# A change to a kernel

A Trainium2 kernel in raw Bass. Each change is traced through the code before it is run; then its result is given, and at the end why.

## The inputs

From the reference program:

~~~python
kernel_name = 'mk_adaln_d2_jaxref_r8_8c3f34'
~~~

The reference program's inputs, by name, type and shape:

~~~text
L0_attn_x: float32 [1, 2048, 128]
L0_attn_Wq: float32 [128, 128]
L0_attn_bq: float32 [128]
L0_attn_Wk: float32 [128, 128]
L0_attn_bk: float32 [128]
L0_attn_Wv: float32 [128, 128]
L0_attn_bv: float32 [128]
L0_ffn_cn_w1: float32 [128, 128]
L0_ffn_cn_b1: float32 [128]
L0_ffn_cn_w2: float32 [128, 64]
L0_ffn_cn_b2: float32 [64]
L0_ffn_cn_w3: float32 [64, 32]
L0_ffn_cn_b3: float32 [32]
L0_ffn_cn_w4: float32 [32, 1]
L0_ffn_cn_b4: float32 [1]
L0_ffn_gc_w1: float32 [128, 64]
L0_ffn_gc_b1: float32 [64]
L0_ffn_gc_w2: float32 [64, 32]
L0_ffn_gc_b2: float32 [32]
L0_ffn_gc_w3: float32 [32, 1]
L0_ffn_gc_b3: float32 [1]
L0_ffn_adaptive_range: float32 [1]
L0_c: float32 [1, 128]
L0_wmod: float32 [128, 768]
L1_attn_W_qkv: float32 [128, 384]
L1_attn_b_qkv: float32 [384]
L1_attn_W_proj: float32 [128, 128]
L1_attn_b_proj: float32 [128]
L1_ffn_w_router: float32 [8, 128]
L1_ffn_w_fc: float32 [8, 64, 128]
L1_ffn_w_proj: float32 [8, 128, 64]
L1_c: float32 [1, 128]
L1_wmod: float32 [128, 768]
~~~

## The kernel

This version passes the check below. Parts that the changes do not touch are left out, as marked.

~~~python
from contextlib import ExitStack
import concourse.bass as bass
from concourse import mybir
P = 128
C = 512
TPC = C // P
ALU = mybir.AluOpType
ACT = mybir.ActivationFunctionType
AX = mybir.AxisListType
F32 = mybir.dt.float32
BF16 = mybir.dt.bfloat16
LN_EPS = 1e-5
GATE_FLOOR = 0.25
MASKED = -1e30
CYCLES = 3
HEAD_DIM_L1 = 8
EXPERTS = 8
# ... lines 18 to 21 left out
def build(nc, x, Wq, bq, Wk, bk, Wv, bv, cn_w1, cn_b1, cn_w2, cn_b2, cn_w3, cn_b3, cn_w4, cn_b4,
          gc_w1, gc_b1, gc_w2, gc_b2, gc_w3, gc_b3, adaptive_range, c0, wmod0,
          W_qkv, b_qkv, W_proj, b_proj, w_router, w_fc, w_proj, c1, wmod1, out):
    _, S, D = x.shape
    T = S // P
    G = S // C
    H2, H3 = cn_w2.shape[1], cn_w3.shape[1]
# ... lines 29 to 31 left out
    with ExitStack() as ctx:
# ... lines 33 to 40 left out
        hT = ybuf[:, 1, :]
        kT = ybuf[:, 2, :]
        qT = sb("qT", [P, S])
        v = sb("v", [P, T, D])
        ident = sb("ident", [P, P])
# ... lines 46 to 79 left out
        g1s = sb("g1s", [P, H2])
        g2s = sb("g2s", [H2, H3])
        g3s = sb("g3s", [H3, 1])
        g3b = sb("g3b", [H3, P])
# ... lines 84 to 88 left out
        gb1s = sb("gb1s", [H2, 1])
        gb2s = sb("gb2s", [H3, 1])
        gb3s = sb("gb3s", [P, 1])
        gb3h = sb("gb3h", [P, 1])
# ... lines 93 to 95 left out
        ctx_mean = sb("ctx_mean", [P, 1])
        g_a1 = sb("g_a1", [H2, 1])
        g_a2 = sb("g_a2", [H3, 1])
        g_th = sb("g_th", [P, 1])
# ... lines 100 to 104 left out
        bqkv1 = sb("bqkv1", [P, 3])
        bv1_b = sb("bv1_b", [P, P])
        wproj1 = sb("wproj1", [P, P])
        bproj_row = sb("bproj_row", [P, P])
        wvT1 = sb("wvT1", [P, P])
        wvp1 = sb("wvp1", [P, P])
# ... lines 111 to 114 left out
        wrT = sb("wrT", [P, EXPERTS])
# ... lines 116 to 120 left out
        mv = sb("mv", [P, 4 * T, 2])
        veps = sb("veps", [P, 4 * T])
        rstd = sb("rstd", [P, 4 * T])
        nrm = sb("nrm", [P, G, TPC, P])
        probs = sb("probs", [P, 2, S])
        pT = sb("pT", [P, 4, TPC, P])
# ... lines 127 to 131 left out
        scores = sb("scores", [P, 2, S])
# ... lines 133 to 135 left out
        mult = sb("mult", [P, S], BF16)
        edge_bias = sb("edge_bias", [P, 2])
        qbuf = sb("qbuf", [P, 2, P])
# ... lines 139 to 142 left out
        attended = sb("attended", [P, TPC, D])
        vT = qT
        q1T = qT
# ... lines 146 to 151 left out
        a3 = sb("a3", [2 * H3, 2, C])
        warm = sb("warm", [P, 1])
        lg = sb("lg", [P, T, EXPERTS])
        lgmax = sb("lgmax", [P, T])
        ranked = sb("ranked", [P, T, EXPERTS])
# ... lines 157 to 173 stand in the diff
        ld_bias0 = sem("ld_bias0")
        ld_c = sem("ld_c")
# ... lines 176 to 191 left out
        wv1T_ready = sem("wv1T_ready")
        wmoe_ready = sem("wmoe_ready")
        wvp_psum = sem("wvp_psum")
        wvp_ready = sem("wvp_ready")
        dve_chain = sem("dve_chain")
# ... lines 197 to 204 left out
        lnT_psum = sem("lnT_psum")
        lnT_ready = sem("lnT_ready")
        kv_psum = sem("kv_psum")
        kv_ready = sem("kv_ready")
# ... lines 209 to 215 left out
        attn_added = sem("attn_added")
# ... lines 217 to 223 left out
        th_ready = [sem(f"th_ready{r}") for r in range(2)]
        y_ready = [sem(f"y_ready{r}") for r in range(2)]
        tw_psum = sem("tw_psum")
        tw_ready = sem("tw_ready")
        ctx_ready = sem("ctx_ready")
        gc_psum = sem("gc_psum")
        gc_ready = sem("gc_ready")
        gain_ready = sem("gain_ready")
        ffnT_psum = sem("ffnT_psum")
        q1_ready = sem("q1_ready")
        bn_done = sem("bn_done")
        s1_psum = sem("s1_psum")
        s1_ready = sem("s1_ready")
        signs_ready = sem("signs_ready")
        bands_done = sem("bands_done")
        exp1_done = sem("exp1_done")
        p1T_psum = sem("p1T_psum")
        p1T_ready = sem("p1T_ready")
        attn1_psum = sem("attn1_psum")
        attn1_added = sem("attn1_added")
# ... lines 244 to 247 left out
        fc_psum = sem("fc_psum")
        mask_psum = sem("mask_psum")
        relu_ready = sem("relu_ready")
# ... lines 251 to 258 left out
            return sum(nchunks(j) for j in range(i))
        def width(i, c):
# ... lines 261 to 272 stand in the diff
        OUT_BANK = (4, 7)
        PICK_BANK = (5, 0)
# ... lines 275 to 279 left out
        QKV_JOBS = 4 * G
# ... lines 281 to 334 left out
        def _(pool):
# ... lines 336 to 351 left out
            def ln_rstd(ph, g):
# ... lines 353 to 355 left out
                pool.tensor_scalar(veps[:, s], mv[:, s, 1], LN_EPS, None, ALU.add).then_inc(pool_chain, 1)
                pool.wait_ge(pool_chain, n + (3 if ph == 0 else 4))
                pool.tensor_tensor(rstd[:, s], veps[:, s], neghalf[:, :], ALU.pow).then_inc(rstd_ready, 1)
# ... lines 359 to 375 left out
            for g in range(G):
                pool.wait_ge(norm_ready, g + 1)
                pool.tensor_tensor(xres[:, g * TPC:(g + 1) * TPC, :], xres[:, g * TPC:(g + 1) * TPC, :],
                                   add0_row[:, :].unsqueeze(1).to_broadcast([P, TPC, P]),
                                   ALU.add).then_inc(res_biased, 1)
            for g in range(G):
                ln_rstd(1, g)
            for g in range(G):
                ln_rstd(2, g)
# ... lines 385 to 391 stand in the diff
                pool.wait_ge(stats_ready, g + (3 * G + 1))
                pool.tensor_tensor(veps[:, s], mv[:, s, 1], epsilon[:, :], ALU.add).then_inc(pool_chain, 1)
                pool.wait_ge(pool_chain, g + (3 * G + 4))
                pool.tensor_tensor(rstd[:, s], veps[:, s], neghalf[:, :], ALU.pow).then_inc(rstd_ready, 1)
                pool.tensor_copy(xres[:, bass.ds(g * TPC, TPC), :], attended[:, :, :]).then_inc(res_biased, 1)
            pool.wait_ge(kv_ready, 3)
# ... lines 398 to 400 left out
            for g in range(G):
                pool.wait_ge(norm_ready, 2 * G + g + 1)
                pool.tensor_tensor(xres[:, g * TPC:(g + 1) * TPC, :], xres[:, g * TPC:(g + 1) * TPC, :],
                                   add1_row[:, :].unsqueeze(1).to_broadcast([P, TPC, P]),
# ... lines 405 to 411 stand in the diff
                    next_query(g * TPC + (t + 5), (t + 1) % 2)
# ... lines 413 to 418 left out
        def _(act):
# ... lines 420 to 427 left out
            nc.scalar.activation(tanh_c[:, :], c_col[:, :], ACT.Tanh, scale=0.5).then_inc(tanh_c_ready, 1)
            act.wait_ge(w0T_psum, 1)
            nc.scalar.activation(wqkvT0[:, 0:2, :], bank[0].rearrange("p (n e) -> p n e", n=4)[:, 0:2, :],
                                 ACT.Copy).then_inc(w0T_ready, 1)
            def affine(dst, g, src, layer, shift, scale):
                return nc.scalar.activation(dst[:, g * C:(g + 1) * C], src, ACT.Identity,
                                            bias=modc[:, layer, shift:shift + 1],
                                            scale=modp[:, layer, scale:scale + 1])
            def fetch_side(j):
                act.wait_ge(side_psum, j + 1)
                g, what, src = j // 4, j % 4, side_bank(j)
                if j >= QKV_JOBS:
                    ins = affine(yT, j - QKV_JOBS, src, 0, 3, 4)
                elif what == 0:
                    ins = affine(hT, g, src, 0, 0, 1)
                elif what == 3:
                    ins = nc.scalar.activation(v[:, g * TPC:(g + 1) * TPC, :],
                                               src.rearrange("p (t e) -> p t e", t=TPC), ACT.Copy)
                elif what == 1:
                    ins = nc.scalar.activation(qT[:, g * C:(g + 1) * C], src, ACT.Identity,
                                               bias=bq0_scaled[:, :], scale=SCALE0)
                else:
                    ins = nc.scalar.activation(kT[:, g * C:(g + 1) * C], src, ACT.Identity, bias=bqk0[:, 1:2])
# ... lines 451 to 454 left out
            def exp_tile(i):
# ... lines 456 to 458 left out
                for c in range(nchunks(i)):
                    w = width(i, c)
                    nc.scalar.activation(probs0[i % 3][:, c * C:c * C + w],
                                         bank[(first_chunk(i) + c) % SRING][:, 0:w], ACT.Exp,
                                         bias=negmax[:, i:i + 1],
# ... lines 464 to 477 left out
            def fetch_twisted(k):
                act.wait_ge(tw_psum, k + 1)
                nc.scalar.activation(vT[:, k * C:(k + 1) * C], bank[TWIST_BANK[k]], ACT.Copy).then_inc(tw_ready, 1)
# ... lines 481 to 484 left out
            def gelu2(r, cyc):
                act.wait_ge(h2_psum[r], cyc + 1)
                nc.scalar.activation(a2[:, r, :], bank[4 + r], ACT.Gelu, bias=cb2[:, :]).then_inc(h2_ready[r], 1)
            def gelu3(r, cyc):
                act.wait_ge(h3_psum[r], cyc + 1)
                nc.scalar.activation(a3[:, r, :], bank[4 + r][0:2 * H3, :], ACT.Gelu, bias=cb3[:, :])\
                  .then_inc(h3_ready[r], 1)
            def tanh_z(r, cyc):
                for u in range(2):
# ... lines 494 to 515 stand in the diff
                tanh_z(1, cyc)
                gelu3(0, cyc)
                tanh_z(0, cyc)
            with act.Fori(0, CYCLES - 1) as cyc:
# ... lines 520 to 522 left out
                gelu2(1, cyc + 1)
# ... lines 524 to 576 stand in the diff
                act.wait_ge(bands_done, j + 1)
                nc.scalar.activation(probs[:, u, :], probs[:, u, :], ACT.Exp, bias=negmax1[:, u:u + 1],
# ... lines 579 to 599 stand in the diff
                    attend_act(pair * 2 + u, u, True)
# ... lines 601 to 627 stand in the diff
            square(G * TPC - 1)
        @block.vector
        def _(dve):
            links = [0]
            def link(ins):
                links[0] += 1
                ins.then_inc(dve_chain, 1)
                dve.wait_ge(dve_chain, links[0])
            def nrm_free(n):
# ... lines 637 to 640 left out
                else:
                    dve.wait_ge(lnT_psum, n - 2 * G + 1)
# ... lines 643 to 746 left out
            for i in range(T):
# ... lines 748 to 761 left out
                if i == T - 2:
                    context_part(2)
                if i == T - 1:
                    dve.wait_ge(w1T_psum, 1)
                    nc.vector.tensor_copy(wvT1[:, :], bank[2][:, 0:P]).then_inc(wv1T_ready, 1)
                    nc.vector.tensor_copy(wrT[:, :], bank[2][:, P:P + EXPERTS])
                if i >= TPC and i % TPC == 0:
                    ln_norm(G + i // TPC - 1, i // TPC - 1)
                dve.wait_ge(exp_done, first_chunk(i + 1))
                if n > 1:
                    link(nc.vector.reduce_sum(rsum[:, i:i + 1], rs[:, i, 0:n], AX.X))
                link(nc.vector.reciprocal(rinv[:, i:i + 1], rsum[:, i:i + 1] if n > 1 else rs[:, i, 0:1]))
                dve.wait_ge(attn_psum, i + 1)
                dve.wait_ge(res_biased, i // TPC + 1)
                nc.vector.scalar_tensor_tensor(out=xres[:, i, :], in0=bank[7][:, 0:P], scalar=rinv[:, i:i + 1],
                                               in1=xres[:, i, :], op0=ALU.mult, op1=ALU.add).then_inc(attn_added, 1)
                if i % TPC == TPC - 1:
                    dve.wait_ge(attn_added, i + 1)
# ... lines 780 to 786 left out
            nc.vector.tensor_scalar(ctx_mean[:, :], ctx_sum[:, :], 1.0 / S, None, ALU.mult).then_inc(ctx_ready, 1)
            dve.wait_ge(wvp_psum, 1)
# ... lines 789 to 792 left out
            dve.wait_ge(gc_ready, 3)
# ... lines 794 to 797 left out
            dve.wait_ge(tw_ready, G)
            def coupling(r, u, cyc):
                dve.wait_ge(th_ready[r], cyc * 2 + (u + 1))
                nc.vector.tensor_scalar(cpl[:, r, u, :], th[:, r, u, :], cpl_b[:, :], cpl_a[:, :],
                                        ALU.mult, ALU.add).then_inc(dve_chain, 1)
# ... lines 803 to 831 left out
            def last_gain(g):
# ... lines 833 to 835 left out
                dve.wait_ge(dve_chain, links[0])
                ins = nc.vector.tensor_tensor(gain[:, r, u, :], cpl[:, r, u, :], vT[:, g * C:(g + 1) * C], ALU.mult)
                if g < 2:
                    link(ins)
                    ys = yT_last[:, g * C:(g + 1) * C]
                    ins = nc.vector.tensor_tensor(ys, ys, gain[:, r, u, :], ALU.add)
                ins.then_inc(gain_ready, 1)
# ... lines 843 to 858 left out
            def lower_bands(u, a, b):
                for k in range(2):
                    last = nc.vector.tensor_scalar(band[:, k, a:b], scores[:, u, a:b], BAND_EDGES[k] / SCALE1,
                                                   BAND_STEPS[k], ALU.is_ge, ALU.mult)
                return last
# ... lines 864 to 875 stand in the diff
                  .then_inc(dve_chain, 1)
                if i is not None:
                    add_attention(i, u, t)
                    dve.wait_ge(attn1_added, i + 1)
                dve.wait_ge(dve_chain, at + 1)
                nc.vector.tensor_tensor(band_sum[:, 0, :], band[:, 0, :], band[:, 1, :], ALU.add)
                if i is not None:
                    nc.vector.bn_stats(st[:, 3 * T + t, :], attended[:, t, :]).then_inc(bn_done, 1)
                dve.wait_ge(dve_chain, at + 2)
                nc.vector.tensor_scalar(band_sum[:, 1, :], band[:, 2, :], BAND_STEPS[2], BAND_BASE,
                                        ALU.mult, ALU.add).then_inc(dve_chain, 1)
                if i is not None:
                    dve.wait_ge(bn_done, i + 1)
                dve.wait_ge(dve_chain, at + 3)
                nc.vector.tensor_tensor(mult[:, :], band_sum[:, 0, :], band_sum[:, 1, :], ALU.add)\
                  .then_inc(dve_chain, 1)
# ... lines 892 to 895 left out
                dve.wait_ge(dve_chain, at + 4)
# ... lines 897 to 899 left out
                nc.vector.tensor_tensor_reduce(out=probs[:, u, :], in0=mult[:, :], in1=s, scale=1.0,
                                               scalar=-3.0e38, op0=ALU.mult, op1=ALU.max,
                                               accum_out=max1[:, u:u + 1]).then_inc(dve_chain, 1)
                dve.wait_ge(dve_chain, at + 5)
                nc.vector.tensor_scalar(negmax1[:, u:u + 1], max1[:, u:u + 1], -BAND_UNIT * SCALE1, None, ALU.mult)\
                  .then_inc(bands_done, 1)
            def add_attention(i, u, t):
                dve.wait_ge(attn1_psum, i + 1)
                nc.vector.scalar_tensor_tensor(out=attended[:, t, :], in0=bank[6][:, 0:P], scalar=rinv1[:, u:u + 1],
                                               in1=xres[:, bass.ds(i, 1), :].rearrange("p a d -> p (a d)"),
                                               op0=ALU.mult, op1=ALU.add).then_inc(attn1_added, 1)
            def last_norm(g):
                dve.wait_ge(rstd_ready, g + (3 * G + 1))
# ... lines 913 to 920 stand in the diff
            bands(1, 1, base + BLINKS)
            dve.wait_ge(res_biased, 2 * G)
            dve.wait_ge(lnT_psum, G)
            with dve.Fori(0, G - 1) as g:
# ... lines 925 to 930 left out
                last_norm(g)
            dve.wait_ge(res_biased, 3 * G - 1)
            dve.wait_ge(norm_ready, 4 * G - 1)
            for t in range(2):
# ... lines 935 to 940 stand in the diff
                link(nc.vector.tensor_copy(lg[:, a:b, :], bank[LOGIT_BANK][:, a * EXPERTS:b * EXPERTS]
                                           .rearrange("p (t e) -> p t e", t=n)))
                link(nc.vector.reduce_max(lgmax[:, a:b], lg[:, a:b, :], AX.X))
                link(nc.vector.tensor_tensor(ranked[:, a:b, :], lg[:, a:b, :],
                                             lgmax[:, a:b].unsqueeze(2).to_broadcast([P, n, EXPERTS]), ALU.is_ge))
                link(nc.vector.tensor_tensor(ranked[:, a:b, :], ranked[:, a:b, :], tie_rank[:, a:b, :], ALU.mult))
                link(nc.vector.reduce_max(best[:, a:b], ranked[:, a:b, :], AX.X))
                nc.vector.tensor_tensor(onehot[:, a:b, :], ranked[:, a:b, :],
                                        best[:, a:b].unsqueeze(2).to_broadcast([P, n, EXPERTS]), ALU.is_equal)\
                  .then_inc(onehot_ready, 1)
            add_attention(T - 2, 0, TPC - 2)
# ... lines 952 to 957 stand in the diff
                last = nc.vector.bn_stats(st[:, 3 * T + t, :], attended[:, t, :])
# ... lines 959 to 963 left out
            def add_experts(g):
                dve.wait_ge(moe_psum, (g + 1) * TPC)
                dve.wait_ge(res_biased, 3 * G)
# ... lines 967 to 986 stand in the diff
            add_experts(G - 1)
        @block.tensor
        def _(pe):
            mm = nc.tensor.matmul
            tr = nc.tensor.transpose
# ... lines 992 to 1005 left out
            def ln_transpose(n, dst):
                pe.wait_ge(norm_ready, n + 1)
                for t in range(TPC):
                    last = tr(dst[:, t * P:(t + 1) * P], nrm[:, n % G, t, :], ident[:, :])
                return last
            def side_job(j):
                if j > 4:
                    pe.wait_ge(side_ready, j)
                g, what, dst = j // 4, j % 4, side_bank(j)
# ... lines 1015 to 1072 left out
            def later_weights():
# ... lines 1074 to 1080 left out
                tr(bank[2][:, P:P + EXPERTS], wr_raw[:, :], ident[0:EXPERTS, 0:EXPERTS]).then_inc(w1T_psum, 1)
# ... lines 1082 to 1103 left out
            def layer1(r, u, cyc):
                k = chunk_of(r, u)
                pe.wait_ge(y_ready[r], cyc * 2 + (u + 1))
                mm(bank[2 * r + u], w1s[:, :],
                   ybuf[:, bass.ds(cyc, 1), k * C:(k + 1) * C].rearrange("p a t -> p (a t)"),
                   start=True, stop=True).then_inc(h1_psum[r], 1)
            def twisted(k):
# ... lines 1111 to 1129 stand in the diff
                    last = mm(bank[4 + r][u * H2:(u + 1) * H2, :], w2s[:, :], a1[:, r, u, :], start=True, stop=True)
                last.then_inc(h2_psum[r], 1)
            def layer3(r, cyc):
                pe.wait_ge(h2_ready[r], cyc + 1)
                mm(bank[4 + r][0:2 * H3, :], w3s[:, :], a2[:, r, :], start=True, stop=True).then_inc(h3_psum[r], 1)
            def layer4(r, cyc):
                pe.wait_ge(h3_ready[r], cyc + 1)
# ... lines 1137 to 1152 stand in the diff
                layer4(1, cyc)
                layer3(0, cyc)
# ... lines 1155 to 1159 left out
            def output(g):
                r, u = 1 - g // 2, g % 2
                pe.wait_ge(gain_ready, g + 1)
                for t in range(TPC):
                    dst = bank[FFN_OUT_BANK[g]][:, t * P:(t + 1) * P]
                    last = mm(dst, yT_last[:, g * C + t * P:g * C + (t + 1) * P], gb0_diag[:, :], start=True, stop=(g < 2))
                    if g >= 2:
                        last = mm(dst, gain[:, r, u, t * P:(t + 1) * P], gb0_diag[:, :], start=False, stop=True)
                last.then_inc(ffnT_psum, 1)
# ... lines 1169 to 1171 left out
            layer3(0, CYCLES - 1)
            layer4(0, CYCLES - 1)
            output(0)
            output(1)
# ... lines 1176 to 1247 stand in the diff
                attend(u, u, first=(u == 0))
            with pe.Fori(1, T // 2 - 2) as pair:
# ... lines 1250 to 1262 stand in the diff
                    k = g * TPC + t
                    last = mm(bank[LOGIT_BANK][:, k * EXPERTS:(k + 1) * EXPERTS], hT[:, k * P:(k + 1) * P], wrT[:, :],
                              start=True, stop=True)
                return last
            def expand(n):
                g, c = n // TPC, n % TPC
# ... lines 1269 to 1274 stand in the diff
                    pe.wait_ge(picked_ready, n - 1)
                mm(bank[PICK_BANK[n % 2]], expert_sel[:, c, :, :].rearrange("p u h -> p (u h)"),
# ... lines 1277 to 1293 left out
            def turn_onehot(h):
                a, b = ONEHOT_PARTS[h]
                pe.wait_ge(onehot_ready, 1 if h < 2 else 2)
# ... lines 1297 to 1326 stand in the diff
            for n in range(N - 3, N):
                contract(n)
# ... lines 1329 to 1349 left out
~~~

## The check

Each version is built for the chip and then run in the instruction-level simulator with its race detector on. The run must end, and the outputs must be finite and agree with the reference within bounds. A version can fail by a data race, a semaphore race, a deadlock, NaN or inf, wrong values, a read of memory that it has not written, or a refusal by the build. The simulator fills memory that was never written with NaN and refuses most reads of bytes that still belong to an earlier tile.

## Change 1, to the kernel above

~~~diff
--- before.py
+++ after.py
@@ -157,17 +157,16 @@
         best = sb("best", [P, T])
         onehot = sb("onehot", [P, T, EXPERTS], BF16)
         ohT = sb("ohT", [EXPERTS, S], BF16)
-        lrelu2 = scores[:, 0, 0:2 * C].rearrange("p (r t) -> p r t", r=2)
-        relu_h = [scores[:, 0, 2 * C:3 * C], scores[:, 0, 3 * C:4 * C], scores[:, 1, 0:C]]
-        picked = scores[:, 1, C:4 * C].rearrange("p (r t) -> p r t", r=3)
+        relu_h = [scores[:, 0, i * C:(i + 1) * C] for i in range(3)]
+        lrelu2 = [scores[:, 0, 3 * C:4 * C], scores[:, 1, 0:C]]
+        picked = [scores[:, 1, i * C:(i + 1) * C] for i in range(1, 4)]
         probs0 = [probs[:, 0, :], probs[:, 1, :], scores[:, 0, :]]
         act2 = probs[:, :, :].rearrange("p b (c t) -> p b c t", c=TPC)
         sc4 = ctx.enter_context(nc.psum_tensor("sc4", [P, 4, C], F32))
-        b4 = ctx.enter_context(nc.psum_tensor("b4", [P, C], F32))
-        b5 = ctx.enter_context(nc.psum_tensor("b5", [P, C], F32))
+        turn2 = ctx.enter_context(nc.psum_tensor("turn2", [P, 2, C], F32))
         b6 = ctx.enter_context(nc.psum_tensor("b6", [P, C], F32))
         b7 = ctx.enter_context(nc.psum_tensor("b7", [P, C], F32))
-        bank = [sc4[:, i, :] for i in range(4)] + [b[:, :] for b in (b4, b5, b6, b7)]
+        bank = [sc4[:, i, :] for i in range(4)] + [turn2[:, i, :] for i in range(2)] + [b6[:, :], b7[:, :]]
         oh_ps = [bank[0].bitcast(BF16), bank[1].bitcast(BF16)]
         ld_x = [sem(f"ld_x{g}") for g in range(G)]
         ld_attn0 = sem("ld_attn0")
@@ -261,12 +260,13 @@
             return min(C, (i + 1) * P - c * C)
         SRING = 4
         REST = ((0, 3), (0, 4), (0, 5), (1, 0), (1, 1), (1, 3), (1, 4))
-        KV_BANKS = (2, 3, 0, 1, 2, 3, 4, 5, 4)
-        KV_JOBS = 2 * G + 1
-        EARLY = (G - 1) * C
-        TWIST_BANK = (6, 0, 1, 7)
+        KV_JOBS = (("k", 0, 2), ("v", 0, 3), ("q", 0, 0), ("k", 1, 1), ("v", 1, 2), ("k", 2, 3), ("k", 3, 4),
+                   ("v", 2, 5), ("v", 3, 4), ("q", 1, 5), ("q", 2, 7), ("q", 3, 4))
+        HALF = 2 * C
+        HALVES = S // HALF
+        TWIST_BANK = (6, 5, 7, 1)
+        CONTEXT_BANK = 7
         FFN_OUT_BANK = (0, 1, 4, 5)
-        TURN_BANK = (4, 5, 7, 4)
         LAST_LN_BANK = [bank[b] for b in (7, 7, 0, 7)]
         LOGIT_BANK = 1
         FC_BANK = (2, 3, 6)
@@ -385,7 +385,7 @@
             def place_query(j, u):
                 pool.tensor_copy(qbuf[:, u, :], q1T[:, bass.ds(j * P, P)]).then_inc(q1_ready, 1)
             def next_query(j, u):
-                pool.wait_ge(s1_psum, (j - 1) * G)
+                pool.wait_ge(s1_psum, (j - 1) * HALVES)
                 place_query(j, u)
             def last_rstd(g):
                 s = slice(3 * T, 3 * T + TPC)
@@ -405,7 +405,7 @@
                                    ALU.add).then_inc(res_biased, 1)
             next_query(2, 0)
             next_query(3, 1)
-            pool.wait_ge(kv_ready, KV_JOBS + G - 1)
+            pool.wait_ge(kv_ready, len(KV_JOBS))
             next_query(4, 0)
             with pool.Fori(0, G - 2) as g:
                 for t in range(TPC):
@@ -494,22 +494,25 @@
                     act.wait_ge(z_psum[r], cyc * 2 + (u + 1))
                     nc.scalar.activation(th[:, r, u, :], bank[(6, 2)[r] + u], ACT.Tanh, bias=cb4h[:, :], scale=0.5)\
                   .then_inc(th_ready[r], 1)
-            for k in range(G - 1):
-                fetch_twisted(k)
+            fetch_twisted(0)
+            fetch_twisted(1)
             gelu1(1, 0, 0)
             gelu1(1, 1, 0)
+            fetch_twisted(2)
             fetch_side(T + 3)
-            fetch_twisted(G - 1)
-            act.wait_ge(gc_psum, 1)
-            nc.scalar.activation(g_a1[:, :], bank[5][0:H2, 0:1], ACT.Gelu, bias=gb1s[:, :]).then_inc(gc_ready, 1)
-            act.wait_ge(gc_psum, 2)
-            nc.scalar.activation(g_a2[:, :], bank[5][0:H3, 0:1], ACT.Gelu, bias=gb2s[:, :]).then_inc(gc_ready, 1)
-            act.wait_ge(gc_psum, 3)
-            nc.scalar.activation(g_th[:, :], bank[5][:, 0:1], ACT.Tanh, bias=gb3h[:, :], scale=0.5)\
-                  .then_inc(gc_ready, 1)
+            fetch_twisted(3)
             gelu1(0, 0, 0)
             gelu2(1, 0)
+            act.wait_ge(gc_psum, 1)
+            nc.scalar.activation(g_a1[:, :], bank[CONTEXT_BANK][0:H2, 0:1], ACT.Gelu, bias=gb1s[:, :])\
+              .then_inc(gc_ready, 1)
             gelu1(0, 1, 0)
+            act.wait_ge(gc_psum, 2)
+            nc.scalar.activation(g_a2[:, :], bank[CONTEXT_BANK][0:H3, 0:1], ACT.Gelu, bias=gb2s[:, :])\
+              .then_inc(gc_ready, 1)
+            act.wait_ge(gc_psum, 3)
+            nc.scalar.activation(g_th[:, :], bank[CONTEXT_BANK][:, 0:1], ACT.Tanh, bias=gb3h[:, :], scale=0.5)\
+              .then_inc(gc_ready, 1)
             def cycle_act(cyc):
                 gelu3(1, cyc)
                 gelu2(0, cyc)
@@ -524,53 +527,48 @@
                 gelu1(0, 1, cyc + 1)
             cycle_act(CYCLES - 1)
             nc.scalar.activation(warm[:, :], ones[:, 0:1], ACT.Exp)
-            def fetch_feature_major(dst, g, src, n):
-                nc.scalar.activation(dst[:, g * C:(g + 1) * C], src, ACT.Identity,
-                                     bias=bqkv1[:, n:n + 1]).then_inc(kv_ready, 1)
-            def fetch_scores(j, u, c):
-                act.wait_ge(s1_psum, j * G + (c + 1))
-                nc.scalar.activation(scores[:, u, c * C:(c + 1) * C], bank[c], ACT.Copy).then_inc(s1_ready, 1)
+            def fetch_scores(j, u, h):
+                act.wait_ge(s1_psum, j * HALVES + (h + 1))
+                nc.scalar.activation(scores[:, u, h * HALF:(h + 1) * HALF], sc4[:, 2 * h:2 * h + 2, :]
+                                     .rearrange("p b t -> p (b t)"), ACT.Copy).then_inc(s1_ready, 1)
             def sign_part(u, edge, a, b):
                 return nc.scalar.activation(sign[:, u, edge, a:b], scores[:, u, a:b], ACT.Sign,
                                             bias=edge_bias[:, edge:edge + 1], scale=SCALE1)
             def first_norm_affine(g):
                 act.wait_ge(lnT_psum, g + 1)
                 affine(hT, g, bank[6 + g % 2], 1, 0, 1).then_inc(lnT_ready, 1)
-            def fetch_keys(g, job):
-                act.wait_ge(kv_psum, job + 1)
-                fetch_feature_major(kT, g, bank[KV_BANKS[job]], 1)
-            def fetch_values(g, job):
-                act.wait_ge(kv_psum, job + 1)
-                nc.scalar.activation(v[:, g * TPC:(g + 1) * TPC, :],
-                                     bank[KV_BANKS[job]].rearrange("p (t e) -> p t e", t=TPC), ACT.Copy)\
-                  .then_inc(kv_ready, 1)
+            def fetch_kv(n):
+                what, g, b = KV_JOBS[n]
+                act.wait_ge(kv_psum, n + 1)
+                if what == "v":
+                    ins = nc.scalar.activation(v[:, g * TPC:(g + 1) * TPC, :],
+                                               bank[b].rearrange("p (t e) -> p t e", t=TPC), ACT.Copy)
+                else:
+                    ins = nc.scalar.activation((q1T if what == "q" else kT)[:, g * C:(g + 1) * C], bank[b],
+                                               ACT.Identity, bias=bqkv1[:, "qk".index(what):"qk".index(what) + 1])
+                ins.then_inc(kv_ready, 1)
             first_norm_affine(0)
-            fetch_keys(0, 0)
-            fetch_values(0, 1)
-            act.wait_ge(kv_psum, 3)
-            fetch_feature_major(q1T, 0, bank[KV_BANKS[2]], 0)
-            for g in range(1, G - 1):
-                first_norm_affine(g)
-                fetch_keys(g, 2 * g + 1)
-                fetch_values(g, 2 * g + 2)
+            for n in range(3):
+                fetch_kv(n)
+            first_norm_affine(1)
+            fetch_kv(3)
+            fetch_kv(4)
+            first_norm_affine(2)
+            fetch_kv(5)
+            first_norm_affine(3)
             fetch_scores(0, 0, 0)
+            fetch_kv(6)
+            act.wait_ge(s1_ready, 1)
+            sign_part(0, 0, 0, HALF)
             fetch_scores(0, 0, 1)
-            first_norm_affine(G - 1)
-            fetch_scores(0, 0, 2)
-            fetch_keys(G - 1, 2 * G - 1)
-            fetch_values(G - 1, 2 * G)
-            act.wait_ge(s1_ready, G - 1)
-            sign_part(0, 0, 0, EARLY)
-            fetch_scores(0, 0, 3)
-            sign_part(0, 1, 0, EARLY)
-            act.wait_ge(s1_ready, G)
-            sign_part(0, 0, EARLY, S)
-            sign_part(0, 1, EARLY, S).then_inc(signs_ready, 1)
-            def later_queries(g):
-                act.wait_ge(kv_psum, KV_JOBS + g)
-                fetch_feature_major(q1T, g, bank[(4, 5, 7)[g - 1]], 0)
+            sign_part(0, 1, 0, HALF)
+            act.wait_ge(s1_ready, HALVES)
+            sign_part(0, 0, HALF, S)
+            sign_part(0, 1, HALF, S).then_inc(signs_ready, 1)
+            for n in range(7, len(KV_JOBS)):
+                fetch_kv(n)
             def sign_scores(j, u):
-                act.wait_ge(s1_ready, j * G + G)
+                act.wait_ge(s1_ready, j * HALVES + HALVES)
                 sign_part(u, 0, 0, S)
                 sign_part(u, 1, 0, S).then_inc(signs_ready, 1)
             def attend_act(j, u, scores_too, meanwhile=()):
@@ -579,21 +577,17 @@
                                      scale=BAND_UNIT * SCALE1, accum_out=rsum1[:, u:u + 1]).then_inc(exp1_done, 1)
                 for g in meanwhile:
                     last_affine(g)
-                for c in range(G):
-                    if scores_too and c in (0, 2):
-                        fetch_scores(j + 2, u, c // 2)
-                    if scores_too and c == G - 1:
-                        fetch_scores(j + 2, u, 2)
-                    act.wait_ge(p1T_psum, j * G + (c + 1))
-                    nc.scalar.activation(pT[:, c, :, :], bank[TURN_BANK[c]].rearrange("p (t q) -> p t q", t=TPC),
-                                         ACT.Copy).then_inc(p1T_ready, 1)
+                for h in range(HALVES):
+                    if scores_too:
+                        fetch_scores(j + 2, u, h)
+                    act.wait_ge(p1T_psum, j * HALVES + (h + 1))
+                    nc.scalar.activation(pT[:, 2 * h:2 * h + 2, :, :].rearrange("p c t q -> p (c t q)"),
+                                         turn2[:, :, :].rearrange("p b t -> p (b t)"), ACT.Copy)\
+                      .then_inc(p1T_ready, 1)
                 if scores_too:
-                    fetch_scores(j + 2, u, G - 1)
                     sign_scores(j + 2, u)
-            for c in range(G):
-                if c >= 1:
-                    later_queries(c)
-                fetch_scores(1, 1, c)
+            for h in range(HALVES):
+                fetch_scores(1, 1, h)
             sign_scores(1, 1)
             with act.Fori(0, T // 2 - 2) as pair:
                 for u in range(2):
@@ -601,27 +595,33 @@
             def last_affine(g):
                 act.wait_ge(lnT_psum, G + g + 1)
                 affine(hT, g, LAST_LN_BANK[g], 1, 3, 4).then_inc(lnT_ready, 1)
+            def relu(n):
+                act.wait_ge(fc_psum, n + 1)
+                nc.scalar.activation(relu_h[n % 3], bank[FC_BANK[n % 3]], ACT.Relu).then_inc(relu_ready, 1)
             for j in range(T - TPC, T):
-                attend_act(j, j % 2, j + 2 < T, meanwhile=range(max(j - (T - TPC) - 1, 0), j - (T - TPC)))
+                attend_act(j, j % 2, j + 2 < T, meanwhile={T - 3: (0,), T - 2: (1,)}.get(j, ()))
+                if j == T - 2:
+                    last_affine(2)
+                    relu(0)
+                    relu(1)
             def square(n):
                 act.wait_ge(picked_ready, n + 1)
                 if n >= 2 * TPC:
                     act.wait_ge(moe_psum, n - 2 * TPC + 1)
-                nc.scalar.activation(act2[:, n // TPC % 2, n % TPC, :], picked[:, n % 3, :], ACT.Square, scale=0.5)\
+                nc.scalar.activation(act2[:, n // TPC % 2, n % TPC, :], picked[n % 3], ACT.Square, scale=0.5)\
                   .then_inc(act_ready, 1)
             def fetch_onehot(h):
                 a, b = ONEHOT_PARTS[h]
                 act.wait_ge(ohT_psum, h + 1)
                 nc.scalar.activation(ohT[:, a * P:b * P], onehot_psum(h), ACT.Copy).then_inc(ohT_ready, 1)
+            fetch_onehot(0)
+            fetch_onehot(1)
             for n in range(G * TPC):
-                act.wait_ge(fc_psum, n + 1)
-                nc.scalar.activation(relu_h[n % 3], bank[FC_BANK[n % 3]], ACT.Relu).then_inc(relu_ready, 1)
-                if n == 1:
-                    fetch_onehot(0)
-                    fetch_onehot(1)
-                if n == 3:
+                if n >= 2:
+                    relu(n)
+                if n == 5:
                     last_affine(G - 1)
-                if n == 9:
+                if n == 10:
                     fetch_onehot(2)
                 if n >= 1:
                     square(n - 1)
@@ -864,12 +864,12 @@
             def bands(j, u, at, i=None, t=None):
                 s = scores[:, u, :]
                 if type(j) is int and j == 0:
-                    dve.wait_ge(s1_ready, G - 1)
-                    lower_bands(u, 0, EARLY)
-                    dve.wait_ge(s1_ready, G)
-                    lower_bands(u, EARLY, S).then_inc(dve_chain, 1)
+                    dve.wait_ge(s1_ready, 1)
+                    lower_bands(u, 0, HALF)
+                    dve.wait_ge(s1_ready, HALVES)
+                    lower_bands(u, HALF, S).then_inc(dve_chain, 1)
                 else:
-                    dve.wait_ge(s1_ready, j * G + G)
+                    dve.wait_ge(s1_ready, j * HALVES + HALVES)
                     lower_bands(u, 0, S).then_inc(dve_chain, 1)
                 dve.wait_ge(signs_ready, j + 1)
                 nc.vector.tensor_tensor(band[:, 2, :], sign[:, u, 0, :], sign[:, u, 1, :], ALU.add)\
@@ -913,8 +913,8 @@
                 for t in range(TPC):
                     k = 3 * T + t
                     last = nc.vector.tensor_scalar(nrm[:, bass.ds(g, 1), t, :].rearrange("p a d -> p (a d)"),
-                                                   attended[:, t, :],
-                                                   mv[:, k, 0:1], rstd[:, k:k + 1], ALU.subtract, ALU.mult)
+                                                   attended[:, t, :], mv[:, k, 0:1], rstd[:, k:k + 1],
+                                                   ALU.subtract, ALU.mult)
                 last.then_inc(norm_ready, 1)
             base = links[0]
             bands(0, 0, base)
@@ -935,6 +935,9 @@
                 i = T - TPC + t
                 bands(i + 2, t, base + BLINKS * (i + 2), i, t)
             links[0] = base + BLINKS * T
+            def lrelu_double(n):
+                dve.wait_ge(relu_ready, n + 1)
+                link(nc.vector.tensor_tensor(lrelu2[n % 2], bank[FC_BANK[n % 3]], relu_h[n % 3], ALU.add))
             def choose(part, a, b):
                 n = b - a
                 dve.wait_ge(lg_psum, part + 1)
@@ -952,6 +955,7 @@
             choose(0, 0, T - TPC)
             dve.wait_ge(exp1_done, T)
             link(nc.vector.reciprocal(rinv1[:, 1:2], rsum1[:, 1:2]))
+            lrelu_double(0)
             add_attention(T - 1, 1, TPC - 1)
             dve.wait_ge(attn1_added, T)
             for t in range(TPC - 2, TPC):
@@ -967,20 +971,19 @@
                 xs = xres[:, g * TPC:(g + 1) * TPC, :]
                 nc.vector.tensor_tensor(xs, xs, bank[OUT_BANK[g % 2]].rearrange("p (t e) -> p t e", t=TPC), ALU.add)\
                   .then_inc(out_ready, 1)
-            def lrelu_double(n):
-                dve.wait_ge(relu_ready, n + 1)
-                link(nc.vector.tensor_tensor(lrelu2[:, n % 2, :], bank[FC_BANK[n % 3]], relu_h[n % 3], ALU.add))
-            last_norm(G - 1)
             for g in range(G):
                 for c in range(TPC):
                     n = g * TPC + c
-                    lrelu_double(n)
+                    if n >= 1:
+                        lrelu_double(n)
                     dve.wait_ge(mask_psum, n + 1)
                     if n >= 3:
                         dve.wait_ge(act_ready, n - 2)
-                    nc.vector.tensor_tensor(picked[:, n % 3, :], lrelu2[:, n % 2, :], bank[PICK_BANK[n % 2]], ALU.mult)\
+                    nc.vector.tensor_tensor(picked[n % 3], lrelu2[n % 2], bank[PICK_BANK[n % 2]], ALU.mult)\
                       .then_inc(picked_ready, 1)
-                    if n == 6:
+                    if n == 1:
+                        last_norm(G - 1)
+                    if n == 8:
                         choose(1, T - TPC, T)
                     if c == 3 and g >= 1:
                         add_experts(g - 1)
@@ -1111,19 +1114,17 @@
                 mm(bank[TWIST_BANK[k]], twist[:, :], yT[:, k * C:(k + 1) * C], start=True, stop=True)\
                   .then_inc(tw_psum, 1)
             twisted(0)
-            pe.wait_ge(wmoe_ready, 1)
             twisted(1)
-            twisted(2)
+            pe.wait_ge(wv1T_ready, 1)
             layer1(1, 0, 0)
             layer1(1, 1, 0)
+            pe.wait_ge(attn_added, T)
+            twisted(2)
             side_job(T + 3)
             pe.wait_ge(side_ready, QKV_JOBS + G)
-            pe.wait_ge(attn_added, T)
+            pe.wait_ge(wmoe_ready, 1)
             twisted(3)
-            mm(bank[4][:, 0:P], wvT1[:, :], wproj1[:, :], start=True, stop=True)
-            mm(bank[4][:, P:2 * P], bv1_b[:, :], wproj1[:, :], start=True, stop=True).then_inc(wvp_psum, 1)
-            pe.wait_ge(ctx_ready, 1)
-            mm(bank[5][0:H2, 0:1], g1s[:, :], ctx_mean[:, :], start=True, stop=True).then_inc(gc_psum, 1)
+            layer1(0, 0, 0)
             def layer2(r, cyc):
                 for u in range(2):
                     pe.wait_ge(h1_ready[r], cyc * 2 + (u + 1))
@@ -1137,16 +1138,20 @@
                 for u in range(2):
                     mm(bank[(6, 2)[r] + u], w4b[u * H3:(u + 1) * H3, :], a3[u * H3:(u + 1) * H3, r, :],
                        start=True, stop=True).then_inc(z_psum[r], 1)
-            pe.wait_ge(gc_ready, 1)
-            mm(bank[5][0:H3, 0:1], g2s[:, :], g_a1[:, :], start=True, stop=True).then_inc(gc_psum, 1)
-            pe.wait_ge(gc_ready, 2)
-            mm(bank[5][:, 0:1], g3b[:, :], g_a2[:, :], start=True, stop=True).then_inc(gc_psum, 1)
-            pe.wait_ge(gc_ready, 3)
+            def context_layer(k):
+                pe.wait_ge(*((ctx_ready, 1) if k == 0 else (gc_ready, k)))
+                w, a, m = ((g1s, ctx_mean, H2), (g2s, g_a1, H3), (g3b, g_a2, P))[k]
+                mm(bank[CONTEXT_BANK][0:m, 0:1], w[:, :], a[:, :], start=True, stop=True).then_inc(gc_psum, 1)
+            pe.wait_ge(tw_ready, G - 1)
+            layer2(1, 0)
+            context_layer(0)
+            pe.wait_ge(tw_ready, G)
+            layer1(0, 1, 0)
+            context_layer(1)
+            mm(bank[4][:, 0:P], wvT1[:, :], wproj1[:, :], start=True, stop=True)
+            mm(bank[4][:, P:2 * P], bv1_b[:, :], wproj1[:, :], start=True, stop=True).then_inc(wvp_psum, 1)
+            context_layer(2)
             pe.wait_ge(wvp_ready, 1)
-            pe.wait_ge(tw_ready, G)
-            layer1(0, 0, 0)
-            layer2(1, 0)
-            layer1(0, 1, 0)
             with pe.Fori(0, CYCLES - 1) as cyc:
                 layer3(1, cyc)
                 layer2(0, cyc)
@@ -1176,72 +1181,72 @@
             output(2)
             def features(dst, g, n):
                 return mm(dst, wqkv1[:, n, :], hT[:, g * C:(g + 1) * C], start=True, stop=True)
-            def early_scores(c, n):
-                pe.wait_ge(kv_ready, n)
-                mm(bank[c], qbuf[:, 0, :], kT[:, c * C:(c + 1) * C], start=True, stop=True).then_inc(s1_psum, 1)
-            job = 0
-            for g in range(G):
-                if g == 0:
-                    pe.wait_ge(th_ready[0], 2 * CYCLES)
-                    pe.wait_ge(th_ready[1], 2 * CYCLES)
+            def kv_job(n):
+                what, g, b = KV_JOBS[n]
+                before = [m for m in range(n) if KV_JOBS[m][2] == b]
+                if before:
+                    pe.wait_ge(kv_ready, before[-1] + 1)
+                pe.wait_ge(lnT_ready, g + 1)
+                if what == "v":
+                    for t in range(TPC):
+                        last = mm(bank[b][:, t * P:(t + 1) * P], hT[:, g * C + t * P:g * C + (t + 1) * P],
+                                  wvp1[:, :], start=True, stop=True)
+                else:
+                    last = features(bank[b], g, "qk".index(what))
+                last.then_inc(kv_psum, 1)
+            def first_norm(g):
                 if g >= 2:
                     pe.wait_ge(lnT_ready, g - 1)
                 ln_transpose(2 * G + g, bank[6 + g % 2]).then_inc(lnT_psum, 1)
-                if g == 0:
-                    output(3)
-                if g == G - 1:
-                    early_scores(2, 6)
-                pe.wait_ge(lnT_ready, g + 1)
-                for what in range(3 if g == 0 else 2):
-                    dst = bank[KV_BANKS[job]]
-                    if KV_BANKS[job] in KV_BANKS[:job]:
-                        pe.wait_ge(kv_ready, job - KV_BANKS[job - 1::-1].index(KV_BANKS[job]))
-                    job += 1
-                    if what == 1:
-                        for t in range(TPC):
-                            last = mm(dst[:, t * P:(t + 1) * P], hT[:, g * C + t * P:g * C + (t + 1) * P],
-                                      wvp1[:, :], start=True, stop=True)
-                    else:
-                        last = features(dst, g, 1 if what == 0 else 0)
-                    last.then_inc(kv_psum, 1)
-                if g == G - 2:
-                    pe.wait_ge(q1_ready, 1)
-                    early_scores(0, 3)
-                    early_scores(1, 4)
-            early_scores(3, 8)
+            def early_scores(h, n):
+                pe.wait_ge(kv_ready, n)
+                for c in range(2 * h, 2 * h + 2):
+                    last = mm(bank[c], qbuf[:, 0, :], kT[:, c * C:(c + 1) * C], start=True, stop=True)
+                last.then_inc(s1_psum, 1)
+            pe.wait_ge(th_ready[0], 2 * CYCLES)
+            pe.wait_ge(th_ready[1], 2 * CYCLES)
+            first_norm(0)
+            output(3)
+            for n in range(3):
+                kv_job(n)
+            first_norm(1)
+            kv_job(3)
+            kv_job(4)
+            first_norm(2)
+            kv_job(5)
+            first_norm(3)
+            pe.wait_ge(q1_ready, 1)
+            early_scores(0, 4)
+            kv_job(6)
+            early_scores(1, 7)
+            kv_job(7)
+            kv_job(8)
             def score_tile(j, u):
                 pe.wait_ge(q1_ready, j + 1)
-                for c in range(G):
-                    pe.wait_ge(s1_ready, (j - 1) * G + (c + 1))
-                    mm(bank[c], qbuf[:, u, :], kT[:, c * C:(c + 1) * C], start=True, stop=True).then_inc(s1_psum, 1)
-            def attend(j, u, first=False, after_norm=False):
+                for h in range(HALVES):
+                    pe.wait_ge(s1_ready, (j - 1) * HALVES + (h + 1))
+                    for c in range(2 * h, 2 * h + 2):
+                        last = mm(bank[c], qbuf[:, u, :], kT[:, c * C:(c + 1) * C], start=True, stop=True)
+                    last.then_inc(s1_psum, 1)
+            def attend(j, u, first=False):
                 pe.wait_ge(exp1_done, j + 1)
-                def turn(c):
-                    if c == 0 and not first:
-                        pe.wait_ge(p1T_ready, j * G)
-                    if c == G - 1:
-                        pe.wait_ge(p1T_ready, j * G + 1)
-                    for b in range(TPC):
-                        last = tr(bank[TURN_BANK[c]][:, b * P:(b + 1) * P],
-                                  probs[:, u, c * C + b * P:c * C + (b + 1) * P], ident[:, :])
+                for h in range(HALVES):
+                    if not (first and h == 0):
+                        pe.wait_ge(p1T_ready, j * HALVES + h)
+                    for k in range(HALF // P):
+                        last = tr(turn2[:, k // TPC, k % TPC * P:(k % TPC + 1) * P],
+                                  probs[:, u, h * HALF + k * P:h * HALF + (k + 1) * P], ident[:, :])
                     last.then_inc(p1T_psum, 1)
-                for c in range(G - 1):
-                    if after_norm and TURN_BANK[c] == 7:
-                        pe.wait_ge(lnT_ready, G + j - (T - TPC))
-                    turn(c)
-                for c in range(G):
-                    pe.wait_ge(p1T_ready, j * G + (c + 1))
-                    if c == 0 and not first:
-                        pe.wait_ge(attn1_added, j)
-                    for b in range(TPC):
-                        k = c * TPC + b
-                        last = mm(bank[6][:, 0:P], pT[:, c, b, :], v[:, k, :], start=(k == 0), stop=(k == T - 1))
-                    if c == 0:
-                        turn(G - 1)
+                if not first:
+                    pe.wait_ge(attn1_added, j)
+                for h in range(HALVES):
+                    pe.wait_ge(p1T_ready, j * HALVES + (h + 1))
+                    for k in range(h * HALF // P, (h + 1) * HALF // P):
+                        last = mm(bank[6][:, 0:P], pT[:, k // TPC, k % TPC, :], v[:, k, :],
+                                  start=(k == 0), stop=(k == T - 1))
                 last.then_inc(attn1_psum, 1)
-            pe.wait_ge(kv_ready, KV_JOBS)
-            for g in range(1, G):
-                features(bank[(4, 5, 7)[g - 1]], g, 0).then_inc(kv_psum, 1)
+            for n in range(9, len(KV_JOBS)):
+                kv_job(n)
             score_tile(1, 1)
             for u in range(2):
                 score_tile(2 + u, u)
@@ -1250,13 +1255,6 @@
                 for u in range(2):
                     score_tile(pair * 2 + (2 + u), u)
                     attend(pair * 2 + u, u)
-            for j in range(T - TPC, T - 1):
-                if j + 2 < T:
-                    score_tile(j + 2, j % 2)
-                attend(j, j % 2, after_norm=(j > T - TPC))
-                if j == T - 2:
-                    pe.wait_ge(s1_ready, G * T)
-                ln_transpose(3 * G + j - (T - TPC), LAST_LN_BANK[j - (T - TPC)]).then_inc(lnT_psum, 1)
             def logits(g):
                 pe.wait_ge(lnT_ready, G + g + 1)
                 for t in range(TPC):
@@ -1269,6 +1267,20 @@
                 if n >= 3:
                     pe.wait_ge(picked_ready, n - 2)
                 mm(bank[FC_BANK[n % 3]], wfcT[:, c, :], hT[:, g * C:(g + 1) * C], start=True, stop=True).then_inc(fc_psum, 1)
+            for j in range(T - TPC, T - 1):
+                if j + 2 < T:
+                    score_tile(j + 2, j % 2)
+                attend(j, j % 2)
+                if j == T - 4:
+                    ln_transpose(3 * G, LAST_LN_BANK[0]).then_inc(lnT_psum, 1)
+                if j == T - 3:
+                    pe.wait_ge(lnT_ready, G + 1)
+                    ln_transpose(3 * G + 1, LAST_LN_BANK[1]).then_inc(lnT_psum, 1)
+                    pe.wait_ge(s1_ready, HALVES * T)
+                    ln_transpose(3 * G + 2, LAST_LN_BANK[2]).then_inc(lnT_psum, 1)
+                    logits(0)
+                    expand(0)
+                    expand(1)
             def pick(n):
                 g, c = n // TPC, n % TPC
                 if n >= 2:
@@ -1297,30 +1309,27 @@
                 for t in range(a, b):
                     last = tr(onehot_psum(h)[:, (t - a) * P:(t - a + 1) * P], onehot[:, t, :], identb[:, :])
                 last.then_inc(ohT_psum, 1)
-            logits(0)
             logits(1)
-            expand(0)
-            expand(1)
             logits(2).then_inc(lg_psum, 1)
             attend(T - 1, 1)
             turn_onehot(0)
             turn_onehot(1)
             pe.wait_ge(attn1_added, T)
             expand(2)
-            pe.wait_ge(p1T_ready, G * T)
+            pe.wait_ge(lnT_ready, G + 2)
             pe.wait_ge(ohT_ready, 2)
             N = G * TPC
             for n in range(N):
-                if n == TPC:
+                if n == 6:
                     logits(G - 1).then_inc(lg_psum, 1)
-                if n == 9:
+                if n == 10:
                     turn_onehot(2)
                 if n == N - TPC:
                     pe.wait_ge(ohT_ready, 3)
                 pick(n)
                 if n >= 3:
                     contract(n - 3)
-                if n == 1:
+                if n == 3:
                     ln_transpose(4 * G - 1, LAST_LN_BANK[3]).then_inc(lnT_psum, 1)
                 if 1 <= n < N - 2:
                     expand(n + 2)
~~~

### Trace

1. The hunks in diff order.
- Aliases: `relu_h`, `lrelu2` and `picked` are re-cut over `scores`; `b4` and `b5` become one tensor `turn2`.
- Constants: `KV_JOBS` is now a list of 12 jobs; `HALF`=1024, `HALVES`=2; `TWIST_BANK` goes from (6,0,1,7) to (6,5,7,1); `CONTEXT_BANK`=7.
- Pool: `next_query` waits use `HALVES`; the kv wait uses `len(KV_JOBS)`.
- ACT: twisted, gelu and context are reordered; scores and turned probabilities move in halves of two banks; `fetch_kv`; `relu(0)`, `relu(1)` and the onehot fetches come earlier.
- DVE: `bands` waits in halves; `lrelu_double(0)`, `last_norm(G-1)` and `choose(1)` move.
- PE: the stretch between layer 0 and the cycles is reordered, with waits on `wv1T_ready`, `wmoe_ready` and `attn_added` moved or added; kv jobs, scores, turns and the tail change.

2. Space and operands. `sc4` takes four banks, `turn2` two, `b6` and `b7` one each: eight in all. Each matmul or transpose still writes inside one bank. ACT reads 1024 fp32 across two banks; the Trainium skill gives a ScalarE free limit of 4K for PSUM and says one instruction may read several banks. This closes.

3. kv jobs and banks. Job 2 (q0, bank 0) and job 3 (k1, bank 1) follow `lnT_ready` 1 and 2, as before. Jobs 4 and 5 wait for `kv_ready` 1 and 2 through `before`. Job 6 (bank 4) waits for `lnT_ready` 4. Job 8 waits for `kv_ready` 7, job 9 for 8, job 11 for 9. Job 10 (q2, bank 7) has no earlier job on its bank and waits only for `lnT_ready` 3, while `first_norm_affine(3)` reads bank 7. Is that read open? PE passed `lnT_ready` 4 at jobs 6 and 8, so it is not.

4. Early scores. `early_scores(0, 4)` needs kT chunks 0 and 1 (jobs 0, 3) and free banks 0 and 1 (jobs 2, 3): `kv_ready` 4 covers them. `early_scores(1, 7)` needs jobs 4, 5 and 6: 7 covers them. ACT issues `fetch_kv(6)` before `fetch_scores(0, 0, 1)`, so no cycle forms. Pool's `kv_ready` 3 is job 2, which is q0.

5. Steady state. For j=7, `score_tile(7)` waits for `s1_ready` 13 and 14, both fetches of tile 6. `next_query(j)` waits for `s1_psum` (j-1)*2, the end of tile j-2, which frees its `qbuf` half. In `attend(7)` the first turn waits for `p1T_ready` 14 and the second for 15, so `turn2` is read before it is rewritten. PE's in-order matmuls protect `pT`. For tile 0 the turn has no wait of its own, but `exp1_done` 1 comes after `fetch_kv(11)` on ACT's FIFO.

6. Context and cycles. Bank 7 holds `twisted(2)`; `pe.wait_ge(tw_ready, G - 1)` precedes `context_layer(0)`. `layer2(1, 0)` writes bank 5 after the same wait. Bank 1 receives `layer1(0, 1, 0)` after `tw_ready` 4. The removed `gc_ready` 3 wait on PE matters for bank 7 at `layer4(0, 0)`, which waits for `h3_ready[0]`; `gelu3` follows the `g_th` read on ACT. `wvp_ready` precedes the first `layer2(0)` in bank 4. ACT's sequence gelu2(1), gc 1, gelu1(0,1), gc 2, gc 3 matches PE's sequence, so no deadlock.

7. The moved waits before `layer1(1, 0, 0)`. It writes `bank[2 * r + u]` = bank 2, all 512 columns. The old PE passed `wmoe_ready` first; the new one passes only `wv1T_ready` 1 and `y_ready[1]` 1. The last layer-0 users of bank 2 include the weight transposes, ending in `tr(bank[2][:, P:P + EXPERTS], ...)`. DVE reads them at i = 15:
`nc.vector.tensor_copy(wvT1[:, :], bank[2][:, 0:P]).then_inc(wv1T_ready, 1)`
`nc.vector.tensor_copy(wrT[:, :], bank[2][:, P:P + EXPERTS])`
The increment sits on the first copy. The second copy still reads bank 2, columns 128 to 135, and increments nothing.

8. Can another printed wait order that second read before the matmul? `attn_added` 16 follows it on DVE, but PE waits for that only after both `layer1(1, ...)` calls. `wmoe_ready` now comes later still. `y_ready[1]` 1 concerns chunk 0 of yT and is raised in `context_part(0)`, which DVE issues at i = 13, before i = 15, so that wait does not cover it either. `twisted(0)` and `twisted(1)` contain no wait. PE can therefore pass `wv1T_ready` while the `wrT` copy is queued or running. This is the same bank and quadrants, the collision the Trainium skill's PSUM page warns of, and overlapping columns too. The increment site of `wmoe_ready` and PE's earlier lines are left out; an ordering there is not shown.

9. Other banks in that stretch. Bank 7 gets `twisted(2)` after `attn_added` 16. Banks 0 and 1 are written after `wmoe_ready`. `side_bank` and any earlier occupant of bank 5 are left out.

10. Tail aliases. `relu(0)` and `relu(1)` write `scores[:, 0, 0:1024]` after `attend_act(14)`, whose exp waited for `bands_done` 15, so tile 14's scores are finished. `lrelu_double(0)` writes `scores[:, 0, 1536:2048]`, also free. `picked` and `lrelu2[1]` lie in `scores[:, 1]`, written after tile 15's bands on DVE, which waited for the signs.

11. Tail banks. `ln_transpose(13)` into bank 7 waits for `lnT_ready` 5. `ln_transpose(14)` into bank 0, the logits in bank 1 and `expand(0)`, `expand(1)` in banks 2 and 3 follow `s1_ready` 32. The removed `p1T_ready` wait is covered by `attend(15)`, which waits for 32 itself. The final transpose at n=3 uses bank 7; `logits(3)` at n=6 waits for `lnT_ready` 8 before `contract(4)` reaches bank 7 at n=7.

12. Tail progress. `last_norm(3)` follows pick 1; PE transposes at n=3 after that; ACT's affine at n=5 follows `expand(5)` from n=3; `choose(1)` after pick 8 has `lg_psum` 2 from n=6; `turn_onehot(2)` at n=10 and ACT's fetch at n=10 match. No cycle appears.

13. Weighing. The reworked pipelines close. The one open place is step 7: bank 2 is released by a semaphore carried by the first of two DVE reads, with the wider wait moved behind the write. A left-out wait could cover it. The forecast is a data race between the `wrT` copy and `layer1(1, 0, 0)`.

Verdict before the run: it fails with a data race (chance of passing: 39 in 100).

### Result

The version failed with a data race.

~~~text
PsumBankConflict: PSUM bank conflict (core 0): PE WRITE(sc4) and the earlier DVE READ(sc4) both use PSUM bank 2, partitions 0-31, and nothing orders them: the earlier instruction is DVE instruction #256 and engine PE is only synchronized with DVE instructions through #255.
Prior Instruction I-1236 : DVE TensorCopy out=[dt.float32@wrT_set:[[8, 128], [1, 8]]] in=[dt.float32@sc4_set+1152:[[2048, 128], [1, 8]]] 
Current Instruction I-2575 :  PE Matmult wait:S[y_ready1]>=1 out=[dt.float32@sc4_set+1024:[[2048, 128], [1, 512]]] in=[dt.float32@ybuf_set:[[6144, 128], [1, 512]], dt.float32@w1s_set:[[128, 128], [1, 128]]] start_tensor_calc=True stop_tensor_calc=True tile_size=(128, 128) tile_position=(0, 0)  update:S[h1_psum1]++1
~~~

## Trying a fix

Step 7 found this fault: DVE instruction #256 is the `wrT` copy, #255 the synchronized limit, and I-2575 is `layer1(1, 0, 0)` overwriting bank 2. The repair can make `wv1T_ready` cover both reads; moving its increment to the second copy keeps the earlier `layer1` calls.

~~~diff
--- before.py
+++ after.py
@@ -764,6 +764,6 @@
                 if i == T - 1:
                     dve.wait_ge(w1T_psum, 1)
-                    nc.vector.tensor_copy(wvT1[:, :], bank[2][:, 0:P]).then_inc(wv1T_ready, 1)
-                    nc.vector.tensor_copy(wrT[:, :], bank[2][:, P:P + EXPERTS])
+                    nc.vector.tensor_copy(wvT1[:, :], bank[2][:, 0:P])
+                    nc.vector.tensor_copy(wrT[:, :], bank[2][:, P:P + EXPERTS]).then_inc(wv1T_ready, 1)
                 if i >= TPC and i % TPC == 0:
                     ln_norm(G + i // TPC - 1, i // TPC - 1)
~~~

PE's wait on `wv1T_ready` now covers the later DVE copy and, through DVE's order, the earlier one. The count stays one and no wait lies between the copies, so no new deadlock is expected. A hidden conflict remains possible: `layer1(1, 1, 0)` writes bank 3 before `wmoe_ready`, whose left-out producers may use that bank, and the tail has not yet been run. Passing is somewhat more likely than not. Chance of passing: 68 in 100.

The patched version passed the check.

The run confirms that the unordered read was the fault and that the patched version passes, bank 3 and the tail included; it was not run on a chip. The patch cures the fault: the same wait now covers both copies. It gives up only the earlier signal between them and keeps the early `layer1(1, ...)` calls. The forecast's doubt about bank 3 rested on left-out lines, as it said. The change's other hunks ran only together.

## Why change 1 failed

The deciding rule is the Trainium skill's PSUM page's: two engines on one bank and quadrant must be kept apart by a semaphore, and an increment vouches only for what has completed when it fires. A later read by the same engine is outside it. Before the change PE passed `wmoe_ready` ahead of `layer1(1, 0, 0)`; its increment is left out, but likely came after both copies.

Where the two accesses run at once, a chip can return an error status and wrong read data; where the matmul comes first, the `wrT` copy takes what the matmul left in columns 128 to 135 of bank 2.

The trace in hindsight. Steps 7 and 8 decided it and hold: they named the pair that was reported. Step 8 left open an ordering through left-out lines around `wmoe_ready`; the failing run settles that none existed.

Step 9 left `side_bank` and earlier occupants of bank 5 open, and did not take up bank 3, which `layer1(1, 1, 0)` writes before `wmoe_ready`. The patched version passes, so the checker found no fault at either place.

Step 11's count for `contract(4)` at n=7 holds if the group's bank is `OUT_BANK[g % 2]`, as in `add_experts`; the body of `contract` is left out.

Step 1 is wrong on one point, which does not bear on the fault: only the first two onehot fetches come earlier, while `fetch_onehot(2)` moves later, from `n == 9` to `n == 10`.

To carry over. When a change makes a narrower semaphore the release of a PSUM bank, check that its increment comes with the other engine's last access to that bank and quadrant before the reuse, or with a later compute instruction of that engine, or that another wait covers the accesses that follow the increment.
